# A change to a kernel

A Trainium2 kernel in Tile. Each change is traced through the code before it is run; then its result is given, and at the end why.

## The inputs

From the reference program:

~~~python
kernel_name = 'mk_conv_seq_d2_conv_nchw512_ba0c9a'
def setup_inputs(seed: int = 0):
    np.random.seed(seed)
    _w = jnp.asarray
    def _rec_inputs():
        import jax
        import jax.numpy as jnp
        _gk = jax.random.key(seed)
        x = -0.0003929 + 0.9999 * jax.random.normal(jax.random.fold_in(_gk, 1), (8, 512, 64, 64), jnp.float32)
        return x
    x = _rec_inputs()
    def _L0_conv_setup():
        import jax, jax.numpy as jnp
        import numpy as np
        B, C, H, W = (8, 512, 64, 64)
        K = 8
        def conv1x1(x, w, b):
            return jnp.einsum('bchw,oc->bohw', x, w) + b[None, :, None, None]
        def maxpool2x2(x):
            b, c, h, w = x.shape
            return x.reshape(b, c, h // 2, 2, w // 2, 2).max(axis=(3, 5))
        key = jax.random.key(seed)
        ks = jax.random.split(key, 9)
        Cqk, Cv = (C // K, C // 2)
        sc = lambda fan_in: 1.0 / np.sqrt(fan_in)
        return {'x': jax.random.normal(ks[0], (B, C, H, W), jnp.float32), 'Wf': jax.random.normal(ks[1], (Cqk, C), jnp.float32) * sc(C), 'bf': jnp.zeros((Cqk,), jnp.float32), 'Wg': jax.random.normal(ks[2], (Cqk, C), jnp.float32) * sc(C), 'bg': jnp.zeros((Cqk,), jnp.float32), 'Wh': jax.random.normal(ks[3], (Cv, C), jnp.float32) * sc(C), 'bh': jnp.zeros((Cv,), jnp.float32), 'Wv': jax.random.normal(ks[4], (C, Cv), jnp.float32) * sc(Cv), 'bv': jnp.zeros((C,), jnp.float32), 'gamma': jnp.float32(0.5)}
    _L0_conv_all = _L0_conv_setup()
    _L0_conv_in = {k: v for k, v in _L0_conv_all.items() if k in ('Wf', 'bf', 'Wg', 'bg', 'Wh', 'bh', 'Wv', 'bv', 'gamma', )}
    del _L0_conv_all
    def _L1_conv_setup():
        import jax, jax.numpy as jnp
        import numpy as np
        PARAM = 10.0
        EPS = 1e-10
        def delu(x):
            return PARAM * jax.nn.relu(x) + jnp.exp(PARAM * jnp.minimum(x, 0.0))
        key = jax.random.key(seed)
        ks = jax.random.split(key, 8)
        B, C, H, W = (8, 512, 64, 64)
        d = C // 8
        x = jax.random.normal(ks[0], (B, C, H, W), dtype=jnp.float32)
        wq = jax.random.normal(ks[1], (d, C), dtype=jnp.float32) * 0.02
        bq = jnp.zeros((d,), dtype=jnp.float32)
        wk = jax.random.normal(ks[2], (d, C), dtype=jnp.float32) * 0.02
        bk = jnp.zeros((d,), dtype=jnp.float32)
        wv = jax.random.normal(ks[3], (C, C), dtype=jnp.float32) * 0.02
        bv = jnp.zeros((C,), dtype=jnp.float32)
        gamma = jnp.zeros((1,), dtype=jnp.float32) + 0.5
        return {'x': x, 'wq': wq, 'bq': bq, 'wk': wk, 'bk': bk, 'wv': wv, 'bv': bv, 'gamma': gamma}
    _L1_conv_all = _L1_conv_setup()
    _L1_conv_in = {k: v for k, v in _L1_conv_all.items() if k in ('wq', 'bq', 'wk', 'bk', 'wv', 'bv', 'gamma', )}
    del _L1_conv_all
    return {
        "x": x,
        "L0_conv_Wf": _L0_conv_in["Wf"],
        "L0_conv_bf": _L0_conv_in["bf"],
        "L0_conv_Wg": _L0_conv_in["Wg"],
        "L0_conv_bg": _L0_conv_in["bg"],
        "L0_conv_Wh": _L0_conv_in["Wh"],
        "L0_conv_bh": _L0_conv_in["bh"],
        "L0_conv_Wv": _L0_conv_in["Wv"],
        "L0_conv_bv": _L0_conv_in["bv"],
        "L0_conv_gamma": _L0_conv_in["gamma"],
        "L1_conv_wq": _L1_conv_in["wq"],
        "L1_conv_bq": _L1_conv_in["bq"],
        "L1_conv_wk": _L1_conv_in["wk"],
        "L1_conv_bk": _L1_conv_in["bk"],
        "L1_conv_wv": _L1_conv_in["wv"],
        "L1_conv_bv": _L1_conv_in["bv"],
        "L1_conv_gamma": _L1_conv_in["gamma"],
    }
~~~

## The kernel

This version passes the check below. Parts that the changes do not touch are left out, as marked.

~~~python
from contextlib import ExitStack
import concourse.bass as bass
import concourse.tile as tile
from concourse import mybir
from concourse._compat import with_exitstack
from concourse.masks import make_identity
F32 = mybir.dt.float32
AF = mybir.ActivationFunctionType
ALU = mybir.AluOpType
AX = mybir.AxisListType
PARAM = 10.0
EPS = 1e-10
P = 128
QP = 32
CH = 512
# ... lines 16 to 38 left out
):
    nc = tc.nc
    B, C, H, W = x.shape
    N = H * W
    D = WfT.shape[1]
    CV = WhT.shape[1]
    KT = C // P
    VT = CV // P
    NCHUNK = N // CH
    M = N // 4
    MT = M // P
    NT = CH // P
    TOTAL = B * NCHUNK
    HN = CH // 2
# ... lines 53 to 55 left out
    const = ctx.enter_context(tc.tile_pool(name="const", bufs=1))
    w_p = const.tile([P, 20, P], F32, name="w_p")
    b_fg = const.tile([P, 1], F32, name="b_fg")
    b_h = const.tile([P, VT], F32, name="b_h")
    w_v = const.tile([P, VT, C], F32, name="w_v")
# ... lines 61 to 72 left out
    kk = const.tile([P, CH], F32, name="kk")
# ... lines 74 to 77 left out
    def winograd_weights(name, a11, a12, a21, a22, shape):
        t = const.tile([P, 4] + shape, F32, name=name)
# ... lines 80 to 86 left out
    def product_weights(w_fg, w_h, spare):
# ... lines 88 to 94 left out
        nc.scalar.copy(w[18], a[0, 3])
        nc.scalar.copy(w[17], a[2, 1])
        nc.scalar.copy(w[11], a[1, 3])
# ... lines 98 to 124 left out
    def load_late():
        of_v = WvT.rearrange("(v k q i) o -> v q i k o", v=VT, k=2, q=2)
        for q in range(2):
            for v in range(VT):
                nc.sync.dma_start(out=w_v[bass.ts(2 * q + v, QP)], in_=of_v[v, q])
# ... lines 130 to 141 left out
    def prepare_late(i):
        if i == 0:
            nc.gpsimd.tensor_scalar(w_v, w_v, g0, None, ALU.mult)
        elif i < 5:
# ... lines 146 to 153 left out
    def run(ctx, general):
# ... lines 155 to 157 left out
        image = ctx.enter_context(tc.tile_pool(name="image", bufs=2))
        qpool = ctx.enter_context(tc.tile_pool(name="qpool", bufs=5))
        work1 = ctx.enter_context(tc.tile_pool(name="work1", bufs=1))
        work = ctx.enter_context(tc.tile_pool(name="work", bufs=2))
        temp = ctx.enter_context(tc.tile_pool(name="temp", bufs=7))
        turned = ctx.enter_context(tc.tile_pool(name="turned", bufs=1))
        small = ctx.enter_context(tc.tile_pool(name="small", bufs=4))
        rows = ctx.enter_context(tc.tile_pool(name="rows", bufs=2, space=bass.MemoryType.DRAM))
        spilled = ctx.enter_context(tc.tile_pool(name="spilled", bufs=12, space=bass.MemoryType.DRAM))
        psum = ctx.enter_context(tc.tile_pool(name="psum", bufs=1, space=bass.MemoryType.PSUM))
        ring = {"next": 0, "of": (0, 8), "steady": False}
        def bank(name, tag=None):
            if tag is None:
                first, n = ring["of"]
                tag = f"m{first + ring['next'] % n}"
                ring["next"] += 1
            return psum.tile([P, CH], F32, tag=tag, name=name)
        def fixed(i, late=None):
            if ring["steady"]:
                return f"m{i}"
            return None if late is None or ring["of"] == (0, 8) else f"m{late}"
        def wide(name, i):
            return bank(name, f"m{4 + i}" if ring["of"] == (0, 4) and i < 4 else None)
        def scratch(name):
            return temp.tile([P, CH], F32, tag="t", name=name)
        if not general:
            w_fg = work1.tile([P, VT, CH], F32, tag="o", name="w_fg").rearrange("p v n -> p (v n)")
            w_fg = w_fg[:, 0:CH].rearrange("p (k n) -> p k n", k=KT)
            nc.scalar.dma_start(out=w_fg[:, :, 0:D], in_=WfT.rearrange("(k p) o -> p k o", p=P))
            nc.scalar.dma_start(out=w_fg[:, :, D : 2 * D], in_=WgT.rearrange("(k p) o -> p k o", p=P))
            w_h = work1.tile([P, 2, CH], F32, tag="r", name="w_h").rearrange("p i n -> p (i n)")
            w_h = w_h.rearrange("p (k n) -> p k n", k=KT)
            nc.scalar.dma_start(out=w_h, in_=WhT.rearrange("(k p) o -> p k o", p=P))
            nc.scalar.dma_start(out=b_fg[0:D], in_=bf.rearrange("(p o) -> p o", o=1))
            nc.scalar.dma_start(out=b_fg[D : 2 * D], in_=bg.rearrange("(p o) -> p o", o=1))
            nc.scalar.dma_start(out=b_h, in_=bh.rearrange("(k p) -> p k", p=P))
# ... lines 194 to 199 stand in the diff
            if a == LEAD - 2:
                x_a[a] = xb.tile([P, KT, CH], F32, tag="xb", name=f"xa_{a}")
            elif a < LEAD - 2 and a % 3 < 2:
                if a == 0:
                    x_a["early"] = work1.tile([P, 2, KT, CH], F32, tag="E", name="x_early")
                x_a[a] = x_a["early"][:, a % 3]
            else:
                x_a[a] = xa.tile([P, KT, CH], F32, tag="xa", name=f"xa_{a}")
            if a == 0:
                for k in range(KT):
                    nc.sync.dma_start(out=x_a[a][:, k, :], in_=xr[b, :, k, bass.ts(j, CH)])
            else:
                if a == 1 and not general:
                    nc.gpsimd.tensor_copy(x_a[a][0:1, 0, 0:1], w_fg[0:1, 0, 2 * D - 1 : 2 * D])
                nc.sync.dma_start(out=x_a[a], in_=xr[b, :, :, bass.ts(j, CH)])
        def waits(s):
            return TOTAL - NCHUNK <= s < TOTAL - 1
        def load_b(s):
            b, j = divmod(s, NCHUNK)
            if waits(s - 1) and s % 2:
                x_b[s] = xa.tile([P, KT, CH], F32, tag="xa", name=f"xb_{s}")
            else:
                x_b[s] = xb.tile([P, KT, CH], F32, tag="xb", name=f"xb_{s}")
            nc.sync.dma_start(out=x_b[s], in_=xr[b, :, :, bass.ts(j, CH)])
        st = {}
# ... lines 225 to 231 stand in the diff
                src.rearrange("p (a r b c) -> p a b r c", r=2, b=W // 2, c=2),
                AX.XY, ALU.max,
            )
        def image_of(a):
            b, j = divmod(a, NCHUNK)
            if j == 0 and b not in st:
                st[b] = {
                    "g": image.tile([P, MT // 2, P], F32, tag="g", name=f"g_{b}"),
                    "vT": image.tile([P, MT, CV], F32, tag="vT", name=f"vT_{b}"),
                    "ks": image.tile([P, NCHUNK], F32, tag="ks", name=f"ks_{b}"),
                    "G": image.tile([P, C], F32, tag="G", name=f"G_{b}"),
                }
            return st[b]
# ... lines 245 to 273 left out
        def a_conv(a):
            b, j = divmod(a, NCHUNK)
            v, slots, chains, acc, todo = {}, {}, {}, {}, []
            def at(t, fn, *args):
                todo.append((t, fn, args))
            def rows_of(t):
                return t.rearrange("p (y w) -> p y w", w=W)
            def operand(name):
                if name not in v:
                    if name[0] == "b":
                        v[name] = parity(x_a[a][:, int(name[1]), :], int(name[2]))
                    else:
                        t, i = divmod(B_SLOT[name], 2)
                        if s_early and a % 2:
                            t, i = B_SLOT[name] // 4, B_SLOT[name] % 4
                            if t not in slots:
                                slots[t] = blocks(f"v{t}_{a}", f"T{t + 1}")
                        elif t not in slots:
                            slots[t] = work1.tile([P, 2, HN], F32, tag=f"B{t}", name=f"v{t}_{a}")
# ... lines 293 to 295 left out
            def sums(first, last):
                for i, (to_, x, y, op) in enumerate(B_SUMS[first:last]):
                    e = nc.vector if s_early and first == 0 else nc.gpsimd
                    e.tensor_tensor(operand(to_), operand(x), operand(y), op)
            def product(p):
                c = CHAIN[p]
                if p in HEADS:
                    tag = HEADS[p] - 4 * (s_early and a % 2)
                    chains[c] = bank(f"{c}_{a}", f"m{tag}")[:, 0:HN]
# ... lines 305 to 310 left out
            def into(to_, c, op):
                nc.vector.tensor_tensor(to_, to_, chains[c], op)
            def first_20():
                tag = "o" if s_early and a % 2 else "h"
                acc["h"] = work1.tile([P, 2, VT, HN], F32, tag=tag, name=f"h_{a}")
                nc.scalar.activation(h(2, 0), chains["A"], AF.Identity, bias=b_h[:, 1:2])
            def first_01():
                acc["fg"] = scratch(f"fg_{a}")[:, 0:HN]
                nc.scalar.copy(acc["fg"], chains["B"])
# ... lines 320 to 338 left out
            def out_f():
                f = acc["f"] = scratch(f"fs_{a}")
# ... lines 341 to 343 left out
                nc.scalar.copy(parity(f[0:D], 1), rows_of(acc["fg"][0:D]))
                spills[a] = f
            def out_pool():
                vp = vps[a] = work1.tile([P, VT, P], F32, tag="vp", name=f"vp_{a}")
                m = scratch(f"hm_{a}").rearrange("p (v n) -> p v n", v=VT)
# ... lines 349 to 371 left out
            if s_early:
                zeroth[a] = todo[0]
                first = [todo[1]] + [x for x in todo if x[1] in (first_20, first_01, first_11_21)]
                first += [x for x in todo if x[1] is product and x[2][0] in (1, 3, 8, 14, 17, 2, 4)]
                first += todo[-3:]
                todo[:] = [x for x in todo if x not in first][1:]
                firsts[a] = sorted(first, key=lambda x: x[0])
# ... lines 379 to 394 left out
        def a_direct(a):
            b, j = divmod(a, NCHUNK)
            todo, m = [], []
            def product(k):
                if k == 0:
                    m[:] = [bank(f"F{i}_{a}") for i in range(3)]
# ... lines 401 to 403 left out
            def evict():
                f = spills[a] = scratch(f"fs_{a}")
                nc.scalar.activation(f, m[0], AF.Identity, bias=b_fg)
                h = m_sb["h"] = scratch(f"h0_{a}").rearrange("p (v n) -> p v n", v=VT)
                for v in range(VT):
# ... lines 409 to 414 left out
            def out():
                h, f = m_sb["h"], spills[a]
                for v in range(VT):
# ... lines 418 to 421 left out
                vp = vps[a] = work1.tile([P, VT, P], F32, tag="vp", name=f"vp_{a}")
                h = h.rearrange("p v (n c) -> p c v n", c=2)
                nc.vector.tensor_tensor(vp, h[:, 0], h[:, 1], ALU.max)
                up = slice(D, 2 * D)
                g = scratch(f"gr_{a}")[:, 0:HN]
                nc.vector.tensor_tensor(
                    parity_rows(g[up]), parity(f[up], 0), parity(f[up], 1), ALU.max
                )
                g = g.rearrange("p (n c) -> p c n", c=2)
                nc.vector.tensor_tensor(
                    image_of(a)["g"][half(j % 2), j // 2, :], g[up, 0], g[up, 1], ALU.max
                )
            for k in range(KT):
                todo.append((17.9 + 0.1 * k, product, (k,)))
# ... lines 436 to 445 stand in the diff
        def load_f(n):
            f = work1.tile([P, CH], F32, tag="f", name=f"f_{n}")
# ... lines 448 to 462 stand in the diff
            for v in range(VT):
                nc.tensor.transpose(vT[:, bass.ts(v, P)], vps[a][:, v, :], ident)
            nc.scalar.copy(
                st[b]["vT"][:, j, :].rearrange("p (q v i) -> p v q i", q=NT, v=VT),
                vT[:, 0:CV].rearrange("p (v q i) -> p v q i", v=VT, q=NT),
            )
        def sums_of_v(b):
            hm = MT // 2
            a11, a12, a21, a22 = (
                st[b]["vT"][:, bass.ts(j, hm), bass.ts(i, P)] for i in range(2) for j in range(2)
            )
            s1, s2, s3, s4 = (
                work1.tile([P, hm, P], F32, tag=f"S{i}", name=f"S{i}_{b}") for i in range(1, 5)
# ... lines 476 to 481 left out
            st[b]["v7"] = {1: a11, 2: a12, 3: s4, 4: a22, 5: s1, 6: s2, 7: s3}
        def exponentials():
            if "E" not in late:
                late["E"] = work1.tile([P, MT, CH], F32, tag="E", name="E")
            return late["E"]
        def weigh(s, i):
            g = st[s // NCHUNK]["g"]
            sc = [wide(f"s_{s}_{i}_{e}", 2 * i + e) for e in range(2)]
# ... lines 490 to 495 left out
        def weigh_general(s, t):
            g = st[s // NCHUNK]["g"]
            sc = [bank(f"s_{s}_{t}_{e}") for e in range(2)]
# ... lines 499 to 503 left out
            for e in range(2):
                nmaxs.append(small.tile([P, 1], F32, tag="nmax", name=f"nmax_{s}_{t}_{e}"))
# ... lines 506 to 509 left out
            for e in range(2):
                p = scratch(f"p_{s}_{t}_{e}")
                nc.scalar.activation(p, sc[e], AF.Exp, bias=nmaxs[0])
                tr = bank(f"tr_{s}_{t}_{e}").rearrange("p (i n) -> p i n", n=P)
# ... lines 514 to 520 left out
        def sum_of_e(s, m):
            if m == 2:
                r = sums[s] = work1.tile([P, 2, CH], F32, tag="r", name=f"r_{s}")
                nc.vector.tensor_tensor(r, es[s][:, 0:2, :], es[s][:, 2:4, :], ALU.add)
            elif m < MT:
# ... lines 526 to 529 left out
        def by_quarters(s):
            return s < TOTAL - NCHUNK
        def total(s):
# ... lines 533 to 537 left out
            for i in range(NT):
                nc.tensor.matmul(
                    pt[bass.ts(i, QP), :], ones[:, 0:QP], sums[s][:, 0, bass.ts(i, P)],
                    start=True, stop=True,
                )
        def invert(s):
            if by_quarters(s):
                rq[s] = work1.tile([P, P], F32, tag="rq", name=f"rq_{s}")
# ... lines 546 to 548 left out
        def spread_inverses(s):
            d = rows.tile([NT, P], F32, tag="rd", name=f"rd_{s}")
            nc.sync.dma_start(out=d, in_=rq[s][0:P:QP, :])
            u = rtots[s] = work1.tile([P, CH], F32, tag="rb", name=f"rb_{s}")
            nc.sync.dma_start(out=u, in_=d.rearrange("(o i) n -> o (i n)", o=1).to_broadcast([P, CH]))
        def spread_now(s):
            rtots[s] = bank(f"rtot_{s}", "m3")
            for i in range(NT):
                row = ident[:, i * QP : i * QP + 1].to_broadcast([P, P])
                nc.tensor.matmul(
                    rtots[s][:, bass.ts(i, P)], row, rq[s], start=True, stop=True
                )
        def look(s):
            pt = totals[s]
            nc.scalar.activation(pt, pt, AF.Copy, accum_out=chk[:, 0, s : s + 1])
            nc.scalar.activation(pt, rq[s], AF.Copy, accum_out=chk[:, 1, s : s + 1])
        def block(s, i, j):
            return es[s][:, bass.ts(i, MT // 2), bass.ts(j, HN)]
        def normalize_block(s, i, j):
            b = block(s, i, j)
            r = rtots[s][:, bass.ts(j, HN)].unsqueeze(1).to_broadcast([P, MT // 2, HN])
            nc.vector.tensor_tensor(b, b, r, ALU.mult)
        def sums_of_e(s, i):
            if i == 1:
                te[s] = {1: block(s, 0, 0), 2: block(s, 1, 0), 3: block(s, 1, 1)}
                te[s][5] = blocks(f"T1_{s}", "T1")
                nc.vector.tensor_tensor(te[s][5], block(s, 0, 1), block(s, 0, 0), ALU.subtract)
            elif i == 2:
                te[s][6] = blocks(f"T2_{s}", "T2")
                nc.vector.tensor_tensor(te[s][6], block(s, 1, 1), te[s][5], ALU.subtract)
            elif i == 3:
                te[s][7] = blocks(f"T3_{s}", "T3")
                nc.vector.tensor_tensor(te[s][7], block(s, 1, 1), block(s, 0, 1), ALU.subtract)
            else:
                te[s][4] = blocks(f"T4_{s}", "T4")
                (nc.gpsimd if ring["steady"] else nc.vector).tensor_tensor(te[s][4], te[s][6], block(s, 1, 0), ALU.subtract)
        def attend(s, at, ts):
            v7, hm, m = st[s // NCHUNK]["v7"], MT // 2, {}
            def product(i):
                more = i in (6, 7)
                if not more:
                    m[i] = bank(f"M{i}_{s}", fixed(*{1: (1,), 2: (0, 0), 3: (2, 2), 4: (1, 1), 5: (6,)}[i]))[:, 0:HN]
                a = m[{6: 2, 7: 3}.get(i, i)]
                for k in range(hm):
                    nc.tensor.matmul(
                        a, v7[i][:, k, :], te[s][i][:, k, :], start=not more and k == 0,
                        stop=k == hm - 1, skip_group_check=more,
                    )
                if i == 2:
                    m["u"] = scratch(f"m_{s}")
                    nc.scalar.copy(m["u"][:, 0:HN], m[2])
                if i == 3:
                    nc.scalar.copy(m["u"][:, HN:CH], m[3])
            def out_2():
                o = os_[s] = work1.tile([P, VT, CH], F32, tag="o", name=f"o_{s}")
# ... lines 604 to 607 left out
            def out_7():
                to[s] = blocks(f"to_{s}", "T2")
                nc.scalar.copy(to[s][:, 2], m[3])
# ... lines 611 to 624 left out
        def project(s, at, t, t_store):
# ... lines 626 to 628 left out
            def product(i):
# ... lines 630 to 635 left out
                if not more:
                    m[i] = bank(f"N{i}_{s}", fixed(*{1: (1, 1), 2: (0,), 4: (3,), 7: (2,)}[i])).rearrange("p (k n) -> p k n", k=2)
# ... lines 638 to 643 left out
            def evict(ij):
                u = scratch(f"n{ij[0]}{ij[1]}_{s}").rearrange("p (k n) -> p k n", k=2)
# ... lines 646 to 659 left out
            def store():
                b, j = divmod(s, NCHUNK)
                nc.sync.dma_start(out=outr[b, :, :, bass.ts(j, CH)], in_=x_b[s])
            last = s + LEAD >= TOTAL
            for i, n, n_last in ((1, 0, 0), (2, 1, 1), (4, 2, 2), (6, 4.4, 3), (7, 5.4, 4), (5, 7.4, 6), (3, 9.4, 9)):
                at(t + 0.86 * (n_last if last else n), product, i)
            t_evict, t_add = ((3.45, 6.05), (5.6, 6.3, 8.2, 8.6)) if last else ((4.6, 7.2), (6.2, 6.7, 8.5, 8.9))
# ... lines 667 to 676 left out
        def features(s):
# ... lines 678 to 684 left out
            pks[s] = pk
        def features_exp(s):
            e, pk = s % 2, pks[s]
            ex, r = pks[s] = scratch(f"e_{s}"), scratch(f"r_{s}")
            nc.scalar.activation(ex, pk, AF.Exp, bias=b10_kq[:, e : e + 1], scale=PARAM)
            nc.scalar.activation(r, pk, AF.Relu, bias=b10_kq[:, e : e + 1], scale=PARAM)
        def features_sum(s):
            b, j = divmod(s, NCHUNK)
            ex, r = pks[s]
            if j % 2 == 0:
                qq[s // 2] = qpool.tile([P, CH], F32, tag="qq", name=f"qq_{s // 2}")
            nc.vector.scalar_tensor_tensor(
                kk, ex, 1.0, r, ALU.min, ALU.add, accum_out=st[b]["ks"][:, j : j + 1]
            )
        def copy_q(s):
            q = half(1 - s % 2)
# ... lines 701 to 732 stand in the diff
                if t < NT // 2:
                    nc.vector.tensor_copy(xTs[s][:, t], src)
                else:
                    nc.scalar.copy(xTs[s][:, t], src)
        def turn_k(s):
            pt = bank(f"pkT_{s}").rearrange("p (t n) -> p t n", n=P)
            for t in range(NT):
                nc.tensor.transpose(pt[:, t, :], kk[:, bass.ts(t, P)], ident)
            kTs[s] = work.tile([P, NT, D], F32, tag="kT", name=f"kT_{s}")
            nc.scalar.copy(kTs[s], pt[:, :, half(s % 2)])
        def gather(s, at, t, t_out):
            b, j = divmod(s, NCHUNK)
            G, m = st[b]["G"], {}
            def product():
                pg = m["pg"] = bank(f"pg_{s}", fixed(0))
                for t in range(NT):
                    nc.tensor.matmul(
                        pg[half(t % 2), :], kTs[s][:, t, :], xTs[s][:, t],
# ... lines 751 to 759 left out
        def load_wv1(b):
            if b < B - 1:
                w = yc.tile([P, KT, C], F32, tag="y", name=f"w_v1_{b}")
            else:
                w = image.tile([P, KT, C], F32, tag="vT", name=f"w_v1_{b}")
            st[b]["w_v1"] = w
            nc.sync.dma_start(out=w, in_=wv1r)
        def start_kb(b):
            s = st[b]
# ... lines 769 to 780 left out
                )
        def turn_G_now(b, at, t):
            s = st[b]
            def product():
                pt = bank(f"pGT_{b}").rearrange("p (k d) -> p k d", d=P)[:, :, 0:D]
                for k in range(KT):
                    nc.tensor.matmul(
                        pt[:, k, :], s["G"][:, bass.ts(k, P)], two, start=True, stop=True
                    )
                gT = s["gT"] = work1.tile([P, KT, D], F32, tag="gT", name=f"gT_{b}")
                nc.scalar.mul(gT, pt, g1)
            at(t, product)
        def turn_G(b, at, ts):
# ... lines 794 to 807 stand in the diff
                g = gT.rearrange("p k (h i) -> p h k i", h=2)
                nc.vector.tensor_tensor(g, g2[:, 0], g2[:, 1], ALU.add)
                nc.vector.tensor_scalar(gT, gT, g1, None, ALU.mult)
            for t, fn in zip(ts, (flip, move, out)):
                at(t, fn)
        def make_KV(b, at, t, t_out, t_copy):
            s = st[b]
            hc = C // 2
            def product():
                pkv = s["pkv"] = bank(f"pkv_{b}")
                for k in range(KT):
                    for h in range(2):
                        nc.tensor.matmul(
# ... lines 821 to 823 left out
            def out():
                kv = s["kv"] = work1.tile([P, C], F32, tag="kv", name=f"kv_{b}")
# ... lines 826 to 832 left out
            def copy():
                kv = s["kv"]
                nc.scalar.copy(kv[half(1), 0:hc], kv[half(0), 0:hc])
            at(t, product)
            at(t_out, out)
            at(t_copy, copy)
        def normalize(pair, at, t, t_invert, t_out):
            m = {}
            def product():
                pd = m["pd"] = bank(f"pd_{pair}", fixed(3))[:, 0:P]
                for i in range(NT):
                    nc.tensor.matmul(
                        pd[bass.ts(i, QP), :], kb[:, D - QP // 2 : D + QP // 2],
                        qq[pair][:, bass.ts(i, P)], start=True, stop=True,
                    )
            def inversion():
                rd = scratch(f"rq_pd_{pair}")[:, 0:P]
                nc.vector.reciprocal(rd, m["pd"])
                d = rows.tile([2 * NT, P], F32, tag="rn", name=f"rn_{pair}_row")
                nc.sync.dma_start(out=d, in_=rd[0 : P : QP // 2, :])
                rn = m["rn"] = scratch(f"rn_{pair}")
# ... lines 854 to 859 left out
            def out():
                e = nc.gpsimd if ring["steady"] else nc.vector
                e.tensor_tensor(qq[pair], qq[pair], m["rn"], ALU.mult)
# ... lines 863 to 865 left out
        def finish(pair, ks, at, t, t_out):
            b, jp = divmod(pair, NCHUNK // 2)
            m = {}
            def product():
                kv = st[b]["kv"]
                y = m["y"] = yc.tile([P, 2, 2, CH], F32, tag="y", name=f"y_{pair}_{ks[0]}")
                for i, k in enumerate(ks):
                    for e in (1, 0):
                        pa = wide(f"pa_{pair}_{k}_{e}", 2 * k + e)
                        hf = half(1 - e)
                        nc.tensor.matmul(
                            pa, kv[hf, bass.ts(k, P)], qq[pair][hf, :], start=True, stop=True
                        )
                        nc.scalar.copy(y[:, i, e, :], pa)
# ... lines 880 to 885 left out
            if t_out is None:
# ... lines 887 to 889 left out
        def place(s, *tiles):
            b, j = divmod(s, NCHUNK)
            x_last[s] = []
            for t in tiles:
                k, n = len(x_last[s]), t.shape[1]
                nc.sync.dma_start(out=t, in_=outr[b, :, k : k + n, bass.ts(j, CH)])
                stored.setdefault(s, []).append((t, k, n))
                x_last[s] += [t[:, i, :] for i in range(n)]
        def place_first(s):
            place(s, *(
                work1.tile([P, 2, HN], F32, tag=f"B{k}", name=f"x1_{s}_{k}").rearrange(
                    "p (o i) n -> p o (i n)", o=1
# ... lines 902 to 908 stand in the diff
                    "p (o i) n -> p o (i n)", o=1
                ) for k in range(2)
            ), work1.tile([P, 2, VT, HN], F32, tag="h", name=f"x1_{s}_2").rearrange("p k v n -> p k (v n)"))
        def place_half(s, *tags):
            place(s, *(work1.tile([P, 2, CH], F32, tag=t, name=f"x1_{s}_{t}") for t in tags))
        def place_two(s):
            e = work1.tile([P, MT, CH], F32, tag="E", name=f"x1_{s}")
            place(s, e[:, 0:KT, :])
            place(s + 1, e[:, KT:MT, :])
        def divisors(pair):
            if "d" not in late:
                late["d"] = bank("d").rearrange("p (i t e) -> p i t e", t=NT, e=2)[:, 0 : NCHUNK // 2]
            for t in range(NT):
                nc.tensor.matmul(
                    late["d"][:, pair % (NCHUNK // 2), t, :], qq[pair][:, bass.ts(t, P)],
                    kb[:, 0:P:D], start=True, stop=True,
                )
        def invert_divisors(n):
            if n == 0:
                late["rd"] = small.tile([P, NCHUNK // 2, NT, 2], F32, tag="rd", name="rd")
            i = slice(2 * n, 2 * n + 2)
            nc.vector.reciprocal(late["rd"][:, i], late["d"][:, i])
        def spread(pair):
            u = scratch(f"u_{pair}")
            r = late["rd"][:, pair % (NCHUNK // 2)].rearrange("p t e -> p (t e)")
            nc.scalar.copy(
# ... lines 935 to 939 left out
        def scale(pair):
            nc.vector.tensor_tensor(qq[pair], qq[pair], late[pair], ALU.mult)
        def finish_last(pair, k):
            b, jp = divmod(pair, NCHUNK // 2)
            for e in range(2):
                pa = bank(f"pa_{pair}_{k}_{e}")
                hf = half(1 - e)
                nc.tensor.matmul(
                    pa, st[b]["kv"][hf, bass.ts(k, P)], qq[pair][hf, :], start=True, stop=True
# ... lines 949 to 952 left out
                else:
                    y = scratch(f"y_{pair}_{e}")
                    nc.scalar.copy(y, pa)
                    nc.gpsimd.tensor_tensor(x, x, y, ALU.add)
        def store_last(pair, h):
            for s in (2 * pair, 2 * pair + 1):
                b, j = divmod(s, NCHUNK)
# ... lines 960 to 962 left out
                    if k // (KT // 2) == h:
                        nc.sync.dma_start(out=outr[b, :, k : k + n, bass.ts(j, CH)], in_=t)
        def step(s):
            here, after = 0 <= s < TOTAL, 0 <= s + 1 < TOTAL
            a = s + LEAD
            b, j = divmod(s, NCHUNK)
            b_c = b - 1
            c_here = 0 <= b_c < B
            pair = (b_c * NCHUNK + j) // 2
            work = []
            ring["of"] = (0, 4) if s < 0 else (3, 5) if here else (0, 8)
            ring["steady"] = here and a < TOTAL
# ... lines 975 to 981 stand in the diff
                at(0.0, load_a, a + 2)
            if LEAD <= a + 1 < TOTAL:
                at(32.15, load_a, a + 1)
            if c_here and here and j == 0:
                at(0.6, load_wv1, b_c)
            if here:
                ts = {
                    1: (0.0, None), 2: (1.7, 4.0), 3: (3.45, None), 6: (8.8, 10.7), 7: (10.5, 12.4),
                    4: (12.2, 14.1), 5: (15.8, 17.7),
                } if a <= TOTAL else {
                    1: (0.0, None), 2: (1.7, 4.0), 3: (3.9, None), 6: (14.4, 16.1), 7: (16.2, 17.9),
                    4: (17.9, 19.7), 5: (19.6, 22.5),
                }
                if s == 0:
                    ts.update({6: (4.0, 4.5), 7: (4.1, 4.6), 4: (4.2, 4.7), 5: (4.3, 4.8)})
                attend(s, at, ts)
                at(-0.15 if a <= TOTAL and s else -0.6, sums_of_e, s, 3)
                at(5.6 if a <= TOTAL and s else 0.3, sums_of_e, s, 4)
                if a <= TOTAL and s:
                    at(-0.1, sums_of_e, s, 2)
            if 0 <= s - 1 < TOTAL:
                late_k = waits(s - 1)
                if late_k:
                    at(21.3, features, s - 1)
                    at(24.75, features_exp, s - 1)
                    at(26.2, features_sum, s - 1)
                    at(26.25, copy_q, s - 1)
                elif here:
                    at(11.95 if a <= TOTAL else 0.1, copy_q, s - 1)
                else:
                    at(-0.5, features_exp, s - 1)
# ... lines 1013 to 1026 stand in the diff
                at(5.7 if a < TOTAL else 0.2, start_kb, b_c)
                if a < TOTAL:
                    turn_G(b_c, at, (18.65, 18.75, 38.7))
                else:
                    turn_G_now(b_c, at, 19.5)
                if a >= TOTAL:
                    make_KV(b_c, at, 21.4, 24.2, 24.2)
            if s == TOTAL - NCHUNK:
                at(8.0, late["out"])
            if c_here and here and j == 1 and a <= TOTAL:
                make_KV(b_c, at, 5.5, 5.55, 6.0)
            if c_here and here and j == 0:
                normalize(pair, at, 14.2 if a < TOTAL else 12.65, 15.95 if a < TOTAL else 13.7, 35.9 if a < TOTAL else 38.6)
            if c_here and here and j % 2 == 1 and j < NCHUNK - 1:
                normalize(pair + 1, at, 14.2 if a <= TOTAL else 12.65, 15.95 if a < TOTAL else 22.6 if a <= TOTAL else 13.7, 35.9 if a < TOTAL else 38.6)
            if c_here and here and j % 2 == 1:
# ... lines 1043 to 1046 left out
            if 0 <= a < TOTAL:
# ... lines 1048 to 1052 left out
                for t, fn, args in firsts.pop(a + 1, []) + convs.pop(a):
                    at(t, fn, *args)
                if here:
                    at(37.65, store_f, a)
                if 0 < a <= LEAD:
                    at(5.0, store_f, a - 1)
            if 0 <= s + 2 < TOTAL and s >= -1:
                at(10.0, load_f, s + 2)
            if s == -2:
                at(20.0, load_f, 0)
            if 0 <= a - 1 < TOTAL:
                early = a == NCHUNK
                if early:
                    at(29.2, a_turn, a - 1)
# ... lines 1067 to 1074 stand in the diff
                at(34.3, weigh_two, 0, 0)
                at(34.4, weigh_two, 0, 2)
            if s == -1:
                for m in (2, 4, 6, 8):
                    at(17.0, sum_of_e, 0, m)
            if after:
                n = s + 1
                if here:
                    at(5.7, weigh_two, n, 0)
                    at(7.5, weigh_two, n, 2)
                    for m, t in ((2, 9.3), (4, 10.6), (6, 11.8), (8, 13.1)):
                        at(t, sum_of_e, n, m)
                if not here:
                    t, t_invert = 23.3, 23.31
                elif s == 0:
                    t, t_invert = 20.5, 20.6
                elif a == TOTAL:
                    t, t_invert = 21.2, 22.6
                elif a > TOTAL and s % 2 == 0:
                    t, t_invert = 19.55, 19.6
                elif a > TOTAL:
                    t, t_invert = 17.95, 18.0
                else:
                    t, t_invert = 14.1, 15.9
                at(t, total, n)
                at(t_invert, invert, n)
                if n < 1:
                    at(26.3, spread_now, n)
                elif by_quarters(n):
                    at(t_invert + 0.01, spread_inverses, n)
                if not general:
                    at(19.0 if t_invert == 15.9 and a < TOTAL else 26.0 if t_invert > 22 else 21.5, look, n)
                ts = {0: (28.3, 28.29, 33.5, 33.52), 1: (29.35, 29.4, 31.7, 31.8)}
                for i, t in zip((1, 0, 3, 2), ts.get(n, (36.6, 24.72, 32.3, 27.0) if a < TOTAL and c_here and j % 2 else (36.6, 24.0, 32.3, 25.2) if a < TOTAL else (24.3, 26.0, 27.3, 29.2))):
                    at(t, normalize_block, n, i // 2, i % 2)
                at(36.7 if a < TOTAL and n else 33.6, sums_of_e, n, 1)
                if not (a < TOTAL and n):
                    at(36.0, sums_of_e, n, 2)
            if here:
                project(s, at, *((20.9, 31.15) if a < TOTAL else (24.8, 37.6)))
                if not waits(s):
                    at(33.0 if a < TOTAL else 35.0, features, s)
                    if s < TOTAL - 1:
                        at(36.6 if a < TOTAL else 37.2, features_exp, s)
# ... lines 1119 to 1130 stand in the diff
                at(0.1, load_late)
            if not general and -7 <= s < -1:
                at(8.22, prepare_late, s + 7)
            first = TOTAL - NCHUNK
            if s == TOTAL - 4:
                at(30.0, load_wv1, B - 1)
# ... lines 1137 to 1143 stand in the diff
                at(36.9, place_half, first + 4, "T2", "T4")
            if s == TOTAL:
                pairs = [first // 2 + i for i in range(NCHUNK // 2)]
                x_last[s - 1] = [x_b[s - 1][:, k, :] for k in range(KT)]
                stored[s - 1] = [(x_b[s - 1], 0, KT)]
                at(-0.45, copy_x, s - 1)
                at(0.1, turn_k, s - 1)
                at(0.2, start_kb, B - 1)
                gather(s - 1, at, 0.25, 0.35)
                at(0.4, divisors, pairs[0])
                turn_G_now(B - 1, at, 0.5)
                at(0.6, divisors, pairs[1])
                at(0.7, invert_divisors, 0)
# ... lines 1157 to 1172 left out
            for _, _, fn, args in sorted(work, key=lambda w: w[:2]):
                fn(*args)
        if not general:
            busy = bank("busy")[:, 0:P]
            for _ in range(18):
                nc.tensor.matmul(busy, ones, ones, start=True, stop=True)
            weights = product_weights(w_fg, w_h, work1.tile([P, 2, P * 4], F32, tag="T1", name="spare").rearrange("p i n -> p (i n)").rearrange("p (i n) -> p i n", n=P))
        load_a(0)
        load_a(1)
        for a in range(2):
# ... lines 1183 to 1187 left out
            _, fn, args = zeroth[a]
            fn(*args)
        for _, fn, args in firsts.pop(0, []):
# ... lines 1191 to 1203 left out
    with tc.tile_pool(name="row", bufs=1, space=bass.MemoryType.PSUM) as last:
        row = last.tile([1, P], F32, name="row")
# ... lines 1206 to 1220 left out
def kernel(**inputs):
# ... lines 1222 to 1226 left out
    for name in _INS:
# ... lines 1228 to 1234 left out
        args.append(
            nc.dram_tensor(f"in_{name}_dram", a.shape, mybir.dt.from_np(a.dtype), kind="ExternalInput").ap()
        )
    dt = mybir.dt.from_np(_np.dtype(_OUT[1]))
    args.append(nc.dram_tensor("out_0_dram", _OUT[0], dt, kind="ExternalOutput").ap())
# ... lines 1240 to 1243 left out
~~~

## The check

Each version is built for the chip and then run in the instruction-level simulator with its race detector on. The run must end, and the outputs must be finite and agree with the reference within bounds. A version can fail by a data race, a semaphore race, a deadlock, NaN or inf, wrong values, a read of memory that it has not written, or a refusal by the build. The simulator fills memory that was never written with NaN and refuses most reads of bytes that still belong to an earlier tile. Tile gives a tile its slot at its first write; tiles of one tag take their slots in the order in which the code first writes them, while other ready work may be reordered; a deadlock over slots is found when the kernel is built.

## Change 1, to the kernel above

~~~diff
--- before.py
+++ after.py
@@ -194,6 +194,10 @@
         def blocks(name, tag):
             return work1.tile([P, 4, HN], F32, tag=tag, name=name)
         LEAD = NCHUNK + 1
+        V_RUN = CV // NT
+        V_AT = CH
+        K_AT = CH + V_RUN
+        WIDE = K_AT + P
         x_a, x_b = {}, {}
         def load_a(a):
             b, j = divmod(a, NCHUNK)
@@ -225,7 +229,7 @@
         fs, vps, spills = {}, {}, {}
         th, es, sums, totals, rq, rtots, te, os_, to = ({} for _ in range(9))
         pxs, x_last, stored, late = [], {}, {}, {}
-        kTs, xTs, pks, qq, flipped = ({} for _ in range(5))
+        kTs, xTs, pks, qq, flipped, moved = ({} for _ in range(6))
         def pool(dst, src):
             nc.vector.tensor_reduce(
                 dst.rearrange("p (a b) -> p a b", b=W // 2),
@@ -436,10 +440,22 @@
             todo.append((20.0, evict, ()))
             todo.append((21.0, out, ()))
             convs[a] = todo
-        def across(to_, of, first=0):
-            for q in range(to_.shape[1]):
+        def flips(of):
+            if of not in flipped:
+                flipped[of] = work1.tile([P, NT, WIDE], F32, tag="xf", name=f"xf_{of}")
+            return flipped[of]
+        def move(of, s, a, k=True):
+            u = flipped.pop(of)
+            x = moved[of] = turned.tile([P, NT, WIDE], F32, tag="xT", name=f"xT_{of}")
+            for q in range(NT):
+                first = 0 if s is not None else CH
+                last = WIDE if k and s is not None and q // 2 == s % 2 else V_AT + V_RUN if a is not None else CH
                 for r in range(NT):
-                    nc.sync.dma_start(out=to_[bass.ts(r, QP), q], in_=of[bass.ts(first + q, QP), r])
+                    nc.sync.dma_start(
+                        out=x[bass.ts(r, QP), q, first:last], in_=u[bass.ts(q, QP), r, first:last]
+                    )
+            if s is not None:
+                xTs[s] = x[:, :, 0:CH].rearrange("p q (t k i) -> p t k q i", t=NT, k=KT)
         def store_f(a):
             d = fs[a] = spilled.tile([D, CH], F32, tag="f", name=f"fd_{a}")
             nc.sync.dma_start(out=d, in_=spills.pop(a)[0:D])
@@ -448,15 +464,15 @@
             for e in range(2):
                 nc.sync.dma_start(out=f[half(e)], in_=fs[n])
             fs[n] = f
-        def flip_v(a):
-            u = flipped["v", a] = work1.tile([P, NT, CV // NT], F32, tag="vf", name=f"vf_{a}")
+        def flip_v(a, of):
             nc.vector.transpose(
-                u.rearrange("p q (v i) -> p v q i", v=VT), vps[a].rearrange("p v (q i) -> p v q i", q=NT)
+                flips(of)[:, :, V_AT:K_AT].rearrange("p q (v i) -> p v q i", v=VT),
+                vps[a].rearrange("p v (q i) -> p v q i", q=NT),
             )
-        def move_v(a):
+        def join_v(a, of):
             b, j = divmod(a, NCHUNK)
             v = st[b]["vT"][:, j, :].rearrange("p (q n) -> p q n", q=NT)
-            across(v, flipped.pop(("v", a)))
+            nc.scalar.copy(v, moved[of][:, :, V_AT:K_AT])
         def a_turn(a):
             b, j = divmod(a, NCHUNK)
             vT = bank(f"pvT_{a}", "m2")
@@ -701,32 +717,28 @@
             nc.scalar.copy(qq[s // 2][q, :], kk[q, :])
         def flip_k(s):
             k = half(s % 2)
-            u = flipped["k", s] = work1.tile([P, NT, P], F32, tag="kf", name=f"kf_{s}")
             nc.vector.transpose(
-                u[k].rearrange("p q (t i) -> p t q i", t=NT), kk[k].rearrange("p (t q i) -> p t q i", t=NT, q=NT)
+                flips(s)[k, :, K_AT:WIDE].rearrange("p q (t i) -> p t q i", t=NT),
+                kk[k].rearrange("p (t q i) -> p t q i", t=NT, q=NT),
             )
-        def move_k(s):
+        def join_k(s):
             kT = kTs[s] = work.tile([P, NT, D], F32, tag="kT", name=f"kT_{s}")
-            u = flipped.pop(("k", s)).rearrange("p q (t i) -> p q t i", t=NT)
-            across(kT.rearrange("p t (h i) -> p h t i", h=2), u, s % 2 * 2)
+            u = moved[s][:, bass.ts(s % 2, 2), K_AT:WIDE]
+            nc.scalar.copy(
+                kT.rearrange("p t (h i) -> p h t i", h=2), u.rearrange("p h (t i) -> p h t i", t=NT)
+            )
         def flip_x(s, k):
-            if ("x", s) not in flipped:
-                flipped["x", s] = work1.tile([P, NT, CH], F32, tag="w", name=f"xf_{s}")
             nc.vector.transpose(
-                flipped["x", s].rearrange("p q (t k i) -> p k t q i", t=NT, k=KT)[:, k],
+                flips(s)[:, :, 0:CH].rearrange("p q (t k i) -> p k t q i", t=NT, k=KT)[:, k],
                 x_b[s][:, k, :].rearrange("p (t q i) -> p t q i", t=NT, q=NT),
             )
-        def move_x(s):
-            xT = turned.tile([P, NT, CH], F32, tag="xT", name=f"xT_{s}")
-            across(xT, flipped.pop(("x", s)))
-            xTs[s] = xT.rearrange("p q (t k i) -> p t k q i", t=NT, k=KT)
         def turn_x(s):
             pxs[:] = [bank(f"px_{s}_{t}") for t in range(NT)]
             for t in range(NT):
                 for k in range(KT):
                     nc.tensor.transpose(pxs[t][:, bass.ts(k, P)], x_b[s][:, k, bass.ts(t, P)], ident)
         def copy_x(s):
-            xT = turned.tile([P, NT, CH], F32, tag="xT", name=f"xT_{s}")
+            xT = turned.tile([P, NT, WIDE], F32, tag="xT", name=f"xT_{s}")[:, :, 0:CH]
             xTs[s] = xT.rearrange("p q (t k i) -> p t k q i", t=NT, k=KT)
             for t in range(NT):
                 src = pxs[t].rearrange("p (k q i) -> p k q i", k=KT, q=NT)
@@ -794,14 +806,16 @@
             s = st[b]
             m = {}
             def flip():
-                m["u"] = work1.tile([P, NT, P], F32, tag="kf", name=f"Gf_{b}")
+                m["u"] = scratch(f"Gf_{b}").rearrange("p (q n) -> p q n", q=NT)
                 nc.vector.transpose(
                     m["u"].rearrange("p q (k i) -> p k q i", k=KT),
                     s["G"].rearrange("p (k q i) -> p k q i", k=KT, q=NT),
                 )
             def move():
                 m["g2"] = scratch(f"g2_{b}").rearrange("p (q n) -> p q n", q=NT)
-                across(m["g2"], m["u"])
+                for q in range(NT):
+                    for r in range(NT):
+                        nc.sync.dma_start(out=m["g2"][bass.ts(r, QP), q], in_=m["u"][bass.ts(q, QP), r])
             def out():
                 gT = s["gT"] = work1.tile([P, KT, D], F32, tag="gT", name=f"gT_{b}")
                 g2 = m["g2"].rearrange("p (e h) (k i) -> p e h k i", e=2, k=KT)
@@ -902,7 +916,7 @@
                 ) for k in range(KT)
             ))
         def place_whole(s, tag):
-            place(s, work1.tile([P, KT, CH], F32, tag=tag, name=f"x1_{s}"))
+            place(s, work1.tile([P, NT, WIDE], F32, tag=tag, name=f"x1_{s}")[:, :, 0:CH])
         def place_rest(s):
             place(s, *(
                 work1.tile([P, 2, HN], F32, tag=f"B{4 + k}", name=f"x1_{s}_{k}").rearrange(
@@ -975,7 +989,7 @@
             def at(t, fn, *args):
                 work.append((t, len(work), fn, args))
             if here and s <= TOTAL - NCHUNK:
-                at(5.7 if a <= TOTAL else 0.5, load_b, s)
+                at(8.21 if a <= TOTAL else 0.5, load_b, s)
             if TOTAL - NCHUNK <= s < TOTAL - 1:
                 at(24.9, load_b, s + 1)
             if 0 <= a and a + 2 < LEAD:
@@ -1013,14 +1027,15 @@
                     at(-0.4, features_sum, s - 1)
                     at(-0.39, copy_q, s - 1)
                 if late_k:
-                    at(26.21, flip_k, s - 1)
-                    at(26.22, move_k, s - 1)
+                    at(29.3, turn_k, s - 1)
                 elif here and a <= TOTAL:
                     at(-0.13, flip_k, s - 1)
-                    at(-0.12, move_k, s - 1)
                     for k in range(KT):
                         at(5.61 + 0.01 * k, flip_x, s - 1, k)
-                    at(5.65, move_x, s - 1)
+                    at(8.2, move, s - 1, s - 1, a - 1)
+                    at(12.0, join_k, s - 1)
+                elif here:
+                    at(3.6, join_k, s - 1)
                 if here:
                     gather(s - 1, at, *((30.9, 32.6) if late_k else (13.9, 16.0) if a <= TOTAL else (12.6, 13.5)))
             if c_here and here and j == 0:
@@ -1067,8 +1082,11 @@
                 else:
                     if ("pool", a - 1) in late:
                         at(6.9, late["pool", a - 1])
-                    at(12.0 if here else 18.5, flip_v, a - 1)
-                    at(12.1 if here else 18.7, move_v, a - 1)
+                    of = s - 1 if s > 0 else f"v{a}"
+                    at(8.0 if s > 0 else 18.5, flip_v, a - 1, of)
+                    if s <= 0:
+                        at(18.7, move, of, None, a - 1)
+                    at(13.0 if s > 0 else 28.2, join_v, a - 1, of)
                 if a % NCHUNK == 0:
                     at(29.25 if early else 31.3, sums_of_v, (a - 1) // NCHUNK)
             if s == -2:
@@ -1119,12 +1137,13 @@
                         at(36.65 if a < TOTAL else 37.3, features_sum, s)
                         if a > TOTAL - 1:
                             at(37.4, flip_k, s)
-                            at(37.5, move_k, s)
+                            at(37.5, move, s, s, None)
                 if s < TOTAL - 1:
                     if a >= TOTAL:
                         for k in range(KT):
                             at(36.1 + 0.01 * k, flip_x, s, k)
-                        at(36.2, move_x, s)
+                        if waits(s):
+                            at(36.2, move, s, s, None, False)
                 else:
                     at(40.4, turn_x, s)
             if not general and s == -LEAD:
@@ -1137,7 +1156,7 @@
             if s == TOTAL - 2:
                 at(37.3, place_first, first)
             if s == TOTAL - 1:
-                at(0.7, place_whole, first + 1, "w")
+                at(0.7, place_whole, first + 1, "xf")
                 at(5.0, place_rest, first + 2)
                 at(22.0, place_half, first + 3, "T1", "T3")
                 at(22.1, place_two, first + 5)
~~~

### Trace

1. The diff, hunk by hunk.
   - Constants: CV=256, NT=4, CH=512 give V_RUN=64, V_AT=512, K_AT=576 and WIDE=704. LEAD=9, NCHUNK=8, TOTAL=64.
   - A dict `moved` is added.
   - `across` becomes `flips(of)` (work1 tag "xf", one slot, [P,4,704]) and `move(of, s, a, k)` (16 sync DMAs into tag "xT", [P,4,704]).
   - `flip_v`/`join_v`, `flip_k`/`join_k` and `flip_x` use columns 512:576, 576:704 and 0:512. `move_x` goes.
   - `copy_x` takes a WIDE tile and slices 0:512.
   - `turn_G` takes its flip tile from scratch and writes the DMA loop inline.
   - `place_whole` takes the "xf" shape and is called with tag "xf".
   - `load_b` goes from 5.7 to 8.21.
   - The schedule changes: `turn_k` for late chunks, a `move` at 8.2, joins at 12.0/13.0/3.6, start-up moves at 18.7, and tail moves at 37.5 and 36.2.

2. Space. Old "w" 8192 + "vf" 1024 + "kf" 2048 = 11264 bytes. New "xf" is 4·704·4 = 11264 bytes, so that part is unchanged. "xT" goes from 8192 to 11264, a growth of 3072 bytes per partition. The xa, xb and yc depths and several const tiles are left out, so no total can be formed.

3. Mapping of `move`. Old: `to_[r block, q] = of[q block, r]`. New: `x[bass.ts(r, QP), q, first:last]` from `u[bass.ts(q, QP), r, first:last]`, the same blocks. For k, the old `first = s%2*2` with h in 0..1 is now `bass.ts(s % 2, 2)` on q, the same q pair. The shapes agree: kT as [p,2,4,32] and the source as [p,2,4,32]; v as [p,4,64] and the source as [p,4,64]. The joins are ScalarE copies SBUF to SBUF, legal. The partition comes from dim 0 in every DMA, as the Trainium skill's DMA page requires.

4. Start-up, s=-8 with a=1. `of="v1"`; `flip_v(0,"v1")` at 18.5 writes 512:576 on all partitions. `move("v1", None, 0)` at 18.7: first=512, and the condition stops at `s is not None`, so last=576. It reads exactly what was written. `join_v` at 28.2 reads 512:576 of `moved["v1"]`. s=-1 (a=8) takes `a_turn` instead. s=0 uses "v9" likewise. These trips close.

5. First full trip, s=1, a=10. `flip_k(0)` at -0.13 creates flips(0) and writes its half's 576:704. `flip_x` at 5.61 to 5.64 writes 0:512. `flip_v(9, 0)` at 8.0 writes 512:576. `move(0,0,9)` at 8.2: for q=0,1 (q//2 == 0) it reads 0:704, from partitions 0:64, where k was written if `half(0)` is 0:64 (its definition is left out; `f[half(e)]` and `f[0:D]` fit this). For q=2,3 it reads 0:576. Everything read is written. `join_k` at 12.0, `join_v` at 13.0 and `gather` at 13.9 follow.

6. Is `vps` ready at 8.0 rather than 12.0? A late pool runs at 6.9, before 8.0; otherwise it was made in the preceding step. Closed by `at(6.9, late["pool", a - 1])`.

7. Slots, middle trip s=30. flips(29) is first written at -0.13, after `move(28)` at 8.2 of step 29 was the last reader of the old "xf". The new xT is written at 8.2, after the preceding step's `join_v` at 13.0 and gather (product 13.9, out 16.0) were written. No wait circle appears. `load_b` at 8.21 queues behind the moves on sync, and the xb depth is left out; the `flip_x` reads of x_b[s-1] stand earlier at 5.6.

8. Last full trip, s=55, a=64. a<=TOTAL holds and a-1=63, so `flip_v(63, 54)` runs and `move(54,54,63)` is covered as in step 5. In the same step `a >= TOTAL`, so `flip_x(55,k)` runs at 36.1 to 36.13 and creates flips(55). `waits(55)` is false (56 <= 55 fails), so the block with `if a > TOTAL - 1` runs: `flip_k(55)` at 37.4 and `move(55, 55, None)` at 37.5.

9. Does `move(55, 55, None)` read only written bytes? `a is None`, `k=True`, s%2=1. For q=0,1, last=CH, so 0:512, written by `flip_x`. For q=2,3, `last = WIDE`, first=0, so each of 8 DMAs reads `u[bass.ts(q, QP), r, 0:704]` on partitions 64:128. That span includes 512:576. Writers of flips(55): `flip_x` 0:512 and `flip_k` 576:704. `flip_v` with of=55 would need s=56, but then a-1=64 fails `0 <= a - 1 < TOTAL`; and `flipped.pop` has removed the entry anyway. So 64 columns for each r on partitions 64:128 are read without any write to this tile. The slot is the single "xf" slot, where tile 54 had its v columns, so the bytes still belong to an earlier tile.

10. Does anything excuse that read? No memset of "xf" is printed, and `flips` only allocates. `join_k(55)` in step 56 reads 576:704 and `gather` reads 0:512, so the stale columns would not change the output; but the read by the DMA itself is what the check refuses. It occurs on every schedule, with no condition on data.

11. Remaining tail. For s=56..62, `move(s, s, None, False)` gives last=512 for all q: clean. K comes from `turn_k(s-1)` at 29.3 after `features_sum` at 26.2 and before `gather` at 30.9. `place_whole(57,"xf")` at step 63 comes after `move(62)` at 36.2 of step 62; its slice [P,4,512] fits `place`. `join_k(55)` at 3.6 of step 56 precedes `gather` at 12.6. `copy_x` writes only 0:512 and only that is read.

12. `turn_G`. The flip tile is now scratch, 2048 bytes, the same size as tag "t", written at 18.65 and read by 16 DMAs at 18.75. The new tile precedes g2 in the same ring of seven, and its readers need g2's slot. Some scratch users are left out, so the exact ring cannot be laid out; no circle shows in printed lines.

13. Weighing. Start-up and steady trips read only written columns. The one certain fault is in step 55: the 0:704 span for q=2,3 passes over the v columns 512:576 that no instruction writes in that tile, with an earlier tile's data in the slot. The unseen space total (+3072 bytes) and the scratch ring are only possibilities. The run should stop at that DMA as a read of bytes that are not this tile's.

Verdict before the run: it reads memory that it has not written, or goes out of bounds (chance of passing: 8 in 100).

### Result

The version read memory that it had not written, or went out of bounds.

~~~text
RuntimeError: Attempt to read data for sbuf tensor xf_55_16958 (id: 2141) accessed memory that's potentially conflicting with
  - xf_54_16745 (line 445, id: 2117)
~~~

## Trying a fix

Step 9 already found it: `xf_55` is read by `move(55, 55, None)`, whose span 0:704 for q=2,3 includes columns 512:576. Nothing writes them in that tile, so they still belong to `xf_54`, allocated at line 445 in `flips`.

~~~diff
--- before.py
+++ after.py
@@ -449,10 +449,14 @@
             x = moved[of] = turned.tile([P, NT, WIDE], F32, tag="xT", name=f"xT_{of}")
             for q in range(NT):
-                first = 0 if s is not None else CH
-                last = WIDE if k and s is not None and q // 2 == s % 2 else V_AT + V_RUN if a is not None else CH
-                for r in range(NT):
-                    nc.sync.dma_start(
-                        out=x[bass.ts(r, QP), q, first:last], in_=u[bass.ts(q, QP), r, first:last]
-                    )
+                has_k = k and s is not None and q // 2 == s % 2
+                start = 0 if s is not None else CH
+                spans = [(start, WIDE if has_k else K_AT if a is not None else CH)]
+                if has_k and a is None:
+                    spans = [(0, CH), (K_AT, WIDE)]
+                for first, last in spans:
+                    for r in range(NT):
+                        nc.sync.dma_start(
+                            out=x[bass.ts(r, QP), q, first:last], in_=u[bass.ts(q, QP), r, first:last]
+                        )
             if s is not None:
                 xTs[s] = x[:, :, 0:CH].rearrange("p q (t k i) -> p t k q i", t=NT, k=KT)
~~~

With no v part, the eight DMAs for q=2,3 become sixteen, over 0:512 and 576:704, both written by `flip_x` and `flip_k`. `join_k(55)` and `gather` read only those columns of `xT_55`. All other calls keep their spans, and no tile or byte is added. Steps 56 to 62 move 0:512 only. What remains is a fault in the unexecuted tail, such as a value or ordering error, which the printed lines do not show. Chance of passing: 88 in 100.

The patched version passed the check.

The run confirms that reading 0:512 and 576:704 separately removes the refused read and that the tail then passes; it was not run on a chip. The patch cures the fault: the stale columns are no longer read. It gives up the single transfer per block for q = 2, 3 of `move(55, 55, None)`, with eight more DMAs.

## Why change 1 failed

The rule is the stated check: most reads of bytes that still belong to an earlier tile are refused, this DMA's among them, whether or not the result is used. Before the change, separate tiles "w", "kf" and "vf" protected these lines, since x and k could be moved when no v chunk was left.

By the printed code the fault does not reach the outputs: the DMAs copy the stale columns into `xT_55`, but `join_k(55)` reads 576:704 of it, `gather` reads 0:512, and no `join_v` reads the rest. The patch removes the refused read and leaves the values that are used as they were. The failing version was not run on a chip.

The trace in hindsight. Step 9 decided it, and the passing run of the patched version bears it out. Step 6 rested partly on left-out lines for "otherwise it was made in the preceding step"; step 5 took `half(0)` as 0:64 from uses, its definition being left out. The failing run settles step 10's point that the read itself is refused although the data goes unused. The doubts on SBUF space and the scratch ring in steps 2 and 12 did not stop the build, and the patched version, which adds no tile, ran to the end.

To carry over. When separate staging tiles are merged into one wide tile moved by a single span, check every trip in which one part has no work, above all the last ones: its columns stay unwritten in that trip's tile, and the span must leave them out or something must write them first.
